# A change to a kernel

A Trainium2 kernel in raw Bass. Each change is traced through the code before it is run; then its result is given, and at the end why.

## The inputs

From the reference program:

~~~python
kernel_name = 'mk_decoder_preln_d1_seqx_r4_75b89a'
~~~

The reference program's inputs, by name, type and shape:

~~~text
x: float32 [4, 512, 512]
ctx_1024: float32 [4, 512, 256]
L0_attn_Wq: float32 [512, 2048]
L0_attn_Wk: float32 [512, 128]
L0_attn_Wv: float32 [512, 128]
L0_attn_Wo: float32 [2048, 512]
L0_xattn_in_proj_w: float32 [512, 256]
L0_xattn_conv_w: float32 [512, 1, 4]
L0_xattn_conv_b: float32 [512]
L0_xattn_x_proj_w: float32 [48, 512]
L0_xattn_dt_proj_w: float32 [512, 16]
L0_xattn_dt_proj_b: float32 [512]
L0_xattn_A_log: float32 [512, 16]
L0_xattn_D: float32 [512]
L0_ffn_gate_w: float32 [32, 512]
L0_ffn_gate_bias: float32 [32]
L0_ffn_fc1_w: float32 [256, 512]
L0_ffn_fc2_w: float32 [512, 256]
L0_ffn_w1: float32 [32, 256, 256]
L0_ffn_w2: float32 [32, 256, 256]
L0_ffn_shared_up_w: float32 [1024, 512]
L0_ffn_shared_down_w: float32 [512, 1024]
~~~

## The kernel

This version passes the check below. Parts that the changes do not touch are left out, as marked.

~~~python
from contextlib import ExitStack
import concourse.bass as bass
from concourse import mybir
F32 = mybir.dt.float32
F32R = mybir.dt.float32r
ACT = mybir.ActivationFunctionType
ALU = mybir.AluOpType
AX_X = mybir.AxisListType.X
P = 128
T = 512
HI, LO = 0, 1
XK_KHI, XK_KLO, XK_ROWS = 8, 9, 10
# ... lines 13 to 16 left out
        self.B, _, self.D = x.shape
# ... lines 18 to 22 left out
        self.ST = T // P
# ... lines 24 to 26 left out
def split_matmul(pe, out, lhs_hi, lhs_lo, rhs_hi, rhs_lo, start, stop):
    pe.matmul(out, lhs_hi, rhs_hi, start=start, stop=False)
    pe.matmul(out, lhs_hi, rhs_lo, start=False, stop=False)
    return pe.matmul(out, lhs_lo, rhs_hi, start=False, stop=stop)
def split_matmuls(pe, out, lhs, rhs):
    n = len(lhs)
    for k in range(n):
        last = split_matmul(pe, out, *lhs[k], *rhs[k], k == 0, k == n - 1)
    return last
def free_semaphores(nc, sems):
    nc.clear_and_free_semaphores(sems)
    nc.all_engine_barrier()
def layer_norm(dve, chain, n0, src, dst, stats, mv, sc, var_ok, std_ok, std_count, done):
    tiles = src.shape[1]
    for s in range(tiles):
        dve.bn_stats(stats[:, s], src[:, s]).then_inc(chain, 1)
    for s in range(tiles):
        dve.wait_ge(chain, n0 + s + 1)
        dve.bn_aggr(mv[:, s], stats[:, s]).then_inc(chain, 1)
    n = n0 + 2 * tiles
    dve.wait_ge(chain, n)
    dve.tensor_scalar(sc[:, 0], mv[:, :, 1], EPS, None, ALU.add).then_inc(var_ok, 1)
    dve.wait_ge(std_ok, std_count)
    dve.reciprocal(sc[:, 2], sc[:, 1]).then_inc(chain, 1)
    dve.wait_ge(chain, n + 1)
    dve.tensor_tensor(sc[:, 3], sc[:, 0], sc[:, 2], ALU.mult).then_inc(chain, 1)
    dve.wait_ge(chain, n + 2)
    dve.tensor_tensor(sc[:, 4], sc[:, 1], sc[:, 3], ALU.add).then_inc(chain, 1)
    dve.wait_ge(chain, n + 3)
    dve.tensor_scalar(sc[:, 3], sc[:, 4], 0.5, None, ALU.mult).then_inc(chain, 1)
    dve.wait_ge(chain, n + 4)
    dve.reciprocal(sc[:, 5], sc[:, 3]).then_inc(chain, 1)
    dve.wait_ge(chain, n + 5)
    for s in range(tiles):
        done(dve.tensor_scalar(dst[:, s], src[:, s], mv[:, s, 0:1], sc[:, 5, s:s + 1], ALU.subtract, ALU.mult))
    return n + 5
def prepare(nc, dm, g, x, ctx_in, Wq, Wk, Wv, Wo, in_proj, conv_w, conv_b, xproj, dtproj, dt_b, a_log, d_skip, scr):
    B, KT, ST, CT, N, R, H, HD = dm.B, dm.KT, dm.ST, dm.CT, dm.N, dm.R, dm.H, dm.HD
    with ExitStack() as ctx:
        sb = lambda n, s, d=F32: ctx.enter_context(nc.sbuf_tensor(n, s, d))
        ps = lambda n: ctx.enter_context(nc.psum_tensor(n, [P, T], F32))
# ... lines 68 to 83 left out
        wo_in = sb("wo_in", [P, H // B, dm.D])
        wo_sp = sb("wo_sp", [P, H // B, 2, dm.D], F32R)
        x_nat = sb("x_nat", [P, ST, T])
        xn = sb("xn", [P, ST, T])
        stats = sb("stats", [P, ST, 6])
        mv = sb("mv", [P, ST, 2])
# ... lines 90 to 96 stand in the diff
        acc = sb("acc", [P, KT, T])
        u = sb("u", [P, KT, T])
        u_kept = sb("u_kept", [P, KT, T])
        wraw, wi_nat = u_kept[:, :, 0:HD * 2], u_kept[:, :, T - dm.C:]
# ... lines 101 to 105 left out
        mam = sb("mam", [P, 3, KT, T])
        tpx = [ps("tpx0"), ps("tpx1")]
        cps, kps, vps, mps = ps("cps"), ps("kps"), ps("vps"), ps("mps")
        xps = [ps("xps0"), ps("xps1")]
# ... lines 110 to 120 stand in the diff
        wo_v = scr.wo.rearrange("(b h) p two f -> b p h two f", b=B)
        wq_v = scr.wq.rearrange("h p two k c -> k two p h c")
        @block.sync
        def _(sp):
            sp.sem_inc(xk_st, 16)
            sp.sem_inc(v_st, 16)
            sp.sem_inc(mam_st, 64)
            sp.sem_inc(bc_st, 32)
            sp.sem_inc(wq_st, 32)
            sp.dma_start(x_nat[:], x[0].rearrange("(s p) f -> p s f", p=P)).then_inc(x_in, 16)
# ... lines 131 to 141 left out
            sp.sem_inc(wo_st, 16)
            sp.sem_inc(kt_st, 16)
            def weights(f):
                sp.wait_ge(wq_st, f * 32 + 32)
                sp.dma_start(wq_in[:], Wq.rearrange("(k p) n -> k p n", p=P)[f]).then_inc(wq_ld, 16)
                sp.wait_ge(wo_st, f * 16 + 16)
                sp.dma_start(wo_in[:], Wo.rearrange("(b h p) f -> b p h f", p=P, b=B)[f]).then_inc(wo_ld, 16)
            def body(g_, f):
                if f == 0:
                    weights(0)
                if f is not None and f + 1 < B:
# ... lines 153 to 155 left out
                    sp.dma_start(x_nat[:], x[f + 1].rearrange("(s p) f -> p s f", p=P)).then_inc(x_in, 16)
                if g_ is not None:
                    sp.wait_ge(xd_ok, g_ + 1)
                    for two in range(2):
                        sp.dma_start(bc_v[g_, two], xdbl[R + two * N:R + (two + 1) * N, :]).then_inc(bc_st, 16)
                if f is not None:
# ... lines 162 to 165 left out
                    sp.dma_start(wq_v[f, LO], wq_lo[:].bitcast(F32).rearrange("p (h c) -> p h c", c=HD))\
                        .then_inc(wq_st, 16)
                    sp.wait_ge(wo_l, f + 1)
                    sp.dma_start(wo_v[f], wo_sp[:].bitcast(F32)).then_inc(wo_st, 16)
                    sp.wait_ge(xk_lo, f * 4 + 4 + 2)
# ... lines 171 to 178 stand in the diff
                    for e in range(KT):
                        sp.wait_ge(dtu_ok, g_ * 4 + e + 1 + 4)
                        sp.wait_ge(y0_ok, g_ * 4 + e + 1 + 4)
                        sp.dma_start(scr.mam[g_, :, :, e], mam[:, :, e]).then_inc(mam_st, 16)
# ... lines 183 to 185 left out
            sp.wait_ge(wo_st, 16 * B + 16)
            sp.wait_ge(mam_st, 64 * B + 64)
            sp.wait_ge(xk_st, 16 * B + 16)
            sp.wait_ge(kt_st, 16 * B + 16)
            sp.wait_ge(v_st, 16 * B + 16)
            sp.wait_ge(bc_st, 32 * B + 32)
        def correct(eng, g_, e):
            eng.wait_ge(lmin, g_ * 4 + e + 1)
            eng.tensor_tensor(ew[:, e], ea[:, e], ew[:, e], ALU.subtract).then_inc(cor_ok, 1)
        def sum_dt(eng, g_, e):
            eng.wait_ge(r_ok, g_ * 4 + e + 1 + 4)
            eng.wait_ge(cor_ok, g_ * 4 + e + 1 + 4)
            eng.wait_ge(mam_st, g_ * 64 + 64)
            eng.tensor_tensor(mam[:, DT, e], vraw[:, e], ew[:, e], ALU.add).then_inc(dt_ok, 1)
# ... lines 200 to 205 left out
        def _(pool):
            pool.sem_inc(cor_ok, 4)
            pool.sem_inc(dt_ok, 4)
            pool.sem_inc(dtu_ok, 4)
# ... lines 210 to 214 left out
            def body(g_, f):
                if f is not None:
                    pool.wait_ge(wq_h, f + 1)
                    pool.tensor_tensor(wq_lo[:], wq_in[:], wq_hi[:].bitcast(F32), ALU.subtract).then_inc(wq_l, 1)
                    pool.wait_ge(wo_h, f + 1)
                    pool.tensor_tensor(wo_sp[:, :, LO], wo_in[:], wo_sp[:, :, HI].bitcast(F32), ALU.subtract)\
                        .then_inc(wo_l, 1)
# ... lines 222 to 230 left out
            def times_u(g_, e):
                pool.wait_ge(dt_ok, g_ * 4 + e + 1 + 4)
                pool.wait_ge(kept, g_ * 4 + e + 1 + 4)
                pool.tensor_tensor(mam[:, DTU, e], mam[:, DT, e], u_kept[:, e], ALU.mult).then_inc(dtu_ok, 1)
            batches(pool, body)
        @block.scalar
        def _(act):
# ... lines 238 to 240 left out
            act.sem_inc(v_sb, 1)
            act.sem_inc(y0_ok, 4)
            act.wait_ge(w_tp, 1)
            act.copy(wi_t[:, 0], tpx[0][:]).then_inc(w_sb, 1)
            act.wait_ge(w_tp, 2)
            act.copy(wi_t[:, 1], tpx[1][:]).then_inc(w_sb, 1)
            act.wait_ge(w_tp, 3)
            act.copy(xp_t[:], cps[:, 0:KT * (R + 2 * N)]).then_inc(w_sb, 1)
            act.wait_ge(w_tp, 4)
            act.copy(dp_t[:], kps[0:R, :]).then_inc(w_sb, 1)
            act.wait_ge(w_in, 160)
            act.activation(alog[:], alog[:], ACT.Exp).then_inc(a_ok, 1)
            def body(g_, f):
                if f is not None:
                    for k in range(CT):
                        act.wait_ge(c_ps, f * 2 + k + 1)
                        act.copy(c_t[:, k], cps[:]).then_inc(ct_ok, 1)
                    act.wait_ge(var_ok, f + 1)
                    act.activation(sc[:, 1], sc[:, 0], ACT.Sqrt).then_inc(std_ok, 1)
                    for e in range(KT):
                        act.wait_ge(x_ps, f * 4 + e + 1)
                        act.wait_ge(conv, f * 16 + 13 + e)
                        act.copy(x_pad[:, e, 3:3 + T], xps[e % 2][:]).then_inc(xpad_ok, 1)
                if g_ is not None:
                    act.wait_ge(m_ps, g_ * 5 + 1 + 5)
                    act.wait_ge(bc_st, g_ * 32 + 32)
                    act.copy(xdbl[:], mps[0:R + 2 * N, :]).then_inc(xd_ok, 1)
                if f is not None:
                    act.wait_ge(wo_ld, f * 16 + 16)
                    act.wait_ge(wo_st, f * 16 + 16)
                    act.copy(wo_sp[:, :, HI], wo_in[:]).then_inc(wo_h, 1)
                    for k in range(KT):
                        if k == 0:
                            act.wait_ge(xk_st, f * 16 + 16)
                        act.wait_ge(tpx_ps, f * 4 + k + 1 + 4)
                        act.copy(xk[:, k], tpx[k % 2][:]).then_inc(xk_hi, 1)
                    for e in range(KT):
                        if e == 0:
                            act.wait_ge(m_ps, f * 5 + 1)
                        act.wait_ge(kept, f * 4 + e + 1)
                        act.wait_ge(conv, f * 16 + 12 + e + 1 + 16)
                        act.activation(u[:, e], acc[:, e], ACT.Silu).then_inc(u_ok, 1)
                if g_ is not None:
                    for e in range(KT):
                        act.wait_ge(av, g_ * 4 + e + 1)
                        act.activation(ea[:, e], ea[:, e], ACT.Exp).then_inc(e_ok, 1)
                    for e in range(KT):
                        act.wait_ge(e_ok, g_ * 4 + e + 1)
                        act.wait_ge(r_ok, g_ * 4 + e + 1)
                        act.activation(el[:, e], ea[:, e], ACT.Ln, bias=1.0).then_inc(l_ok, 1)
                if f is not None:
                    act.wait_ge(k_ps, f + 1)
                    act.wait_ge(kt_st, f * 16 + 16)
                    act.copy(xk[:, XK_KHI], kps[:]).then_inc(k_hi, 1)
                    act.wait_ge(v_ps, f * 2 + 1)
# ... lines 296 to 302 stand in the diff
                        act.wait_ge(kept, g_ * 4 + e + 1 + 4)
                        act.activation(mam[:, Y0, e], u_kept[:, e], ACT.Copy, scale=dsk[:, e:e + 1]).then_inc(y0_ok, 1)
            batches(act, body)
        @block.vector
        def _(dve):
            dve.sem_inc(xk_lo, 2)
            dve.sem_inc(k_lo, 1)
            dve.sem_inc(conv, 16)
# ... lines 311 to 316 stand in the diff
            dve.wait_ge(w_spl, 2)
            dve.tensor_tensor(wk_sp[:, LO], wraw[:, :, 0:HD], wk_sp[:, HI].bitcast(F32), ALU.subtract).then_inc(w_spl, 1)
            dve.tensor_tensor(wv_sp[:, LO], wraw[:, :, HD:2 * HD], wv_sp[:, HI].bitcast(F32),
                              ALU.subtract).then_inc(w_spl, 1)
            dve.wait_ge(a_ok, 1)
            dve.tensor_scalar(g.a_neg[:].rearrange("p n k -> p k n"), alog[:], -1.0, None, ALU.mult).then_inc(a_ok, 1)
            dve.wait_ge(zpad, 1)
            def convolve(f, j):
                for e in range(KT):
                    if j == 0:
                        dve.wait_ge(xpad_ok, f * 4 + e + 1 + 2)
                        dve.wait_ge(u_ok, f * 4 + e + 1)
                        ins = dve.tensor_scalar(acc[:, e], x_pad[:, e, 3:3 + T], cw[:, e, 3:4], cb[:, e:e + 1],
                                                ALU.mult, ALU.add)
                    else:
                        dve.wait_ge(conv, f * 16 + (j - 1) * 4 + e + 1 + 16)
                        ins = dve.scalar_tensor_tensor(acc[:, e], x_pad[:, e, 3 - j:3 - j + T],
                                                       cw[:, e, 3 - j:4 - j], acc[:, e], ALU.mult, ALU.add)
                    ins.then_inc(conv, 1)
            def x_low(f, k):
                dve.wait_ge(xk_hi, f * 4 + k + 1)
                dve.tensor_tensor(xk[:, 4 + k], tpx[k % 2][:], xk[:, k].bitcast(F32), ALU.subtract).then_inc(xk_lo, 1)
            def dt_raw(g_, e):
                dve.wait_ge(m_ps, g_ * 5 + e + 2 + 5)
                dve.wait_ge(dt_ok, g_ * 4 + e + 1)
                dve.tensor_scalar(vraw[:, e], dps[e % 2][:], db[:, e:e + 1], None, ALU.add).then_inc(dv, 1)
            def body(g_, f):
                if f is not None:
                    dve.wait_ge(x_in, f * 16 + 16)
                    dve.wait_ge(tpx_ps, f * 4 + 4)
                    n = layer_norm(dve, chain, 0, x_nat, xn, stats, mv, sc, var_ok, std_ok, f + 1,
                                   lambda ins: ins.then_inc(xn_ok, 1))
                    dve.wait_ge(chain, n)
                    dve.wait_ge(xn_ok, f * 4 + 4)
                    dve.sem_clear(chain)
# ... lines 352 to 357 left out
                if g_ is not None:
                    for e in range(KT):
                        dve.wait_ge(u_ok, g_ * 4 + e + 1 + 4)
                        dve.wait_ge(dtu_ok, g_ * 4 + e + 1)
                        dve.wait_ge(y0_ok, g_ * 4 + e + 1)
                        dve.tensor_copy(u_kept[:, e], u[:, e]).then_inc(kept, 1)
# ... lines 364 to 371 left out
                if g_ is not None:
                    for e in range(KT):
                        dve.wait_ge(dv, g_ * 4 + e + 1 + 1)
                        dve.wait_ge(cor_ok, g_ * 4 + e + 1)
                        dve.scalar_tensor_tensor(ea[:, e], vraw[:, e], -1.0, vraw[:, e], ALU.mult, ALU.min)\
                            .then_inc(av, 1)
                    for e in range(KT):
                        dve.wait_ge(e_ok, g_ * 4 + e + 1)
                        dve.tensor_scalar(ew[:, e], ea[:, e], 1.0, -1.0, ALU.add, ALU.add).then_inc(w_ok, 1)
                    for e in range(KT):
                        dve.wait_ge(l_ok, g_ * 4 + e + 1)
                        dve.wait_ge(w_ok, g_ * 4 + e + 1)
                        dve.tensor_tensor(el[:, e], el[:, e], ew[:, e], ALU.min).then_inc(lmin, 1)
                    for e in range(KT):
                        dve.wait_ge(lmin, g_ * 4 + e + 1)
                        dve.scalar_tensor_tensor(vraw[:, e], vraw[:, e], 0.0, el[:, e], ALU.max, ALU.add).then_inc(r_ok, 1)
                        if f is None:
                            sum_dt(dve, g_, e)
# ... lines 390 to 395 stand in the diff
            pe.sem_inc(tpx_ps, 4)
            pe.sem_inc(m_ps, 5)
            pe.wait_ge(ident1, 1)
# ... lines 399 to 419 left out
            def dt_project(g_, e):
                if e >= 2:
                    pe.wait_ge(dv, g_ * 4 + e)
                pe.matmul(dps[e % 2][:], dp_t[:, e * P:e * P + P], xdbl[0:R, :], start=True, stop=True).then_inc(m_ps, 1)
            def context(g_, f):
                for k in range(CT):
                    if k == 0:
                        if g_ is not None:
                            pe.wait_ge(dv, g_ * 4 + 1)
# ... lines 429 to 439 left out
            def body(g_, f):
                if f is not None:
                    context(g_, f)
                if g_ is not None:
                    pe.wait_ge(u_ok, g_ * 4 + 4 + 4)
                    pe.wait_ge(dv, g_ * 4 + 1)
# ... lines 446 to 448 left out
                    pe.wait_ge(xd_ok, g_ + 1)
# ... lines 450 to 454 left out
                if f is None:
                    return
                pe.wait_ge(xk_lo, f * 4 + 4 + 2)
# ... lines 458 to 464 stand in the diff
                    last = pe.transpose(vps[:, s * P:s * P + P], v_t[:, s * P:s * P + P], ident[:])
                last.then_inc(v_ps, 1)
            batches(pe, body)
def attention_and_scan(nc, dm, g, x, scr):
    B, KT, ST, N, H, HD = dm.B, dm.KT, dm.ST, dm.N, dm.H, dm.HD
    GH = 4
    STEPS = GH * ST
# ... lines 472 to 477 left out
    T_LAG, V_LAG = 5, 6
# ... lines 479 to 483 left out
    FIRST_SCAN = [sum(SCANS[:i]) for i in range(STEPS + 1)]
    with ExitStack() as ctx:
        sb = lambda n, s, d=F32: ctx.enter_context(nc.sbuf_tensor(n, s, d))
        ps = lambda n: ctx.enter_context(nc.psum_tensor(n, [P, T], F32))
        ident = g.ident
# ... lines 489 to 498 stand in the diff
        d_a = sb("d_a", [P, DA, T])
        hb = sb("hb", [P, HB, T])
        bcs = sb("bcs", [P, 2, 2, T])
        nmax = sb("nmax", [P, STEPS])
        rsum = sb("rsum", [P, STEPS])
        rinv = sb("rinv", [P, STEPS])
        qps, ops = ps("qps"), ps("ops")
# ... lines 506 to 514 stand in the diff
        wq_in, bc_in, v_in = several("wq_in", GH), several("bc_in", 2), several("v_in", ST)
        dt_in, y_in, y_st = several("dt_in", KT), several("y_in", KT), several("y_st", KT)
        block = ctx.enter_context(nc.Block())
        @block.sync
        def _(sp):
            def load_xk(b):
                sp.dma_start(xk_s[:, b % 2].bitcast(F32), scr.xk[b]).then_inc(xk_in, 16)
            def load_wq(G):
                sp.dma_start(wq_s[:, G % GH].bitcast(F32), scr.wq[G % H]).then_inc(wq_in[G % GH], 16)
            def load_wo(it):
                h0 = it % TPB * GH
                sp.dma_start(wo_s[:].bitcast(F32), scr.wo[h0:h0 + GH].rearrange("h p two f -> p h two f"))\
                    .then_inc(wo_in, 16)
# ... lines 528 to 530 left out
            def load_dt(b, k):
                sp.dma_start(mam_s[:, DT:DTU + 1, k], scr.mam[b, :, DT:DTU + 1, k]).then_inc(dt_in[k], 16)
            def load_y(b, k):
                sp.dma_start(mam_s[:, Y0, k], scr.mam[b, :, Y0, k]).then_inc(y_in[k], 16)
# ... lines 535 to 541 stand in the diff
            for k in range(KT):
                load_dt(0, k)
            load_wq(1)
            load_bc(1)
# ... lines 546 to 551 left out
            sp.wait_ge(q_ps, 1)
            load_wq(GH)
            load_wo(0)
            sp.dma_start(xa[:], x[0].rearrange("(s p) f -> p s f", p=P)).then_inc(x_in, 16)
            for it in range(TURNS):
                b = it // TPB
                new = it % TPB == 0
                for j in range(GH):
# ... lines 560 to 570 left out
                    if new and j == 1 and b:
                        for t in range(ST):
                            sp.wait_ge(pv, it * STEPS - ST + t + 1 + 2)
# ... lines 574 to 577 left out
                    if G + 1 + GH < B * H:
                        sp.wait_ge(q_ps, G + 2)
                        load_wq(G + 1 + GH)
                    if new and j == 1:
                        if b + 1 < B:
                            if b:
                                sp.wait_ge(s_ps, it * STEPS + 8)
                                sp.wait_ge(xk_in, 16 * (b + 1))
                            load_xk(b + 1)
                    if j == 2 and it:
                        sp.wait_ge(out_ps, it * ST + 4)
                        load_wo(it)
                    if j == 3 and new and b:
                        sp.wait_ge(acc, it * ST + 2)
                        sp.dma_start(scr.x1[b - 1], xa[:]).then_inc(x1_st, 16)
                        sp.wait_ge(x1_st, 16 * b)
                        sp.dma_start(xa[:], x[b].rearrange("(s p) f -> p s f", p=P)).then_inc(x_in, 16)
# ... lines 595 to 597 left out
            sp.wait_ge(acc, TURNS * ST + 2)
# ... lines 599 to 602 left out
        class Turn:
            def __init__(self, it, g4, g16, first=False, final=False, tail=False):
                self.it, self.g4, self.g16, self.first, self.final, self.tail = it, g4, g16, first, final, tail
            def has(self, i):
                return not (self.first and i < 0) and not (self.tail and i >= 0) and not (self.final and i >= STEPS)
        def turns(eng, body):
            body(Turn(0, 0, 0, first=True))
            with eng.Fori(1, TURNS - 1) as it:
                body(Turn(it, eng.snap(it * GH), eng.snap(it * STEPS)))
            body(Turn(TURNS - 1, (TURNS - 1) * GH, (TURNS - 1) * STEPS, final=True))
            body(Turn(TURNS, TURNS * GH, TURNS * STEPS, tail=True))
        @block.tensor
        def _(pe):
            pe.sem_inc(s_ps, 8)
            pe.sem_inc(t_ps, 8)
            pe.sem_inc(pv, 2)
            pe.sem_inc(out_ps, 4)
            def project(u, slot, j, k):
                if k == 0:
                    pe.wait_ge(wq_in[j % GH], (u.it + j // GH) * 16 + 16)
                    pe.wait_ge(q_lo, u.g4 + (j + 1))
                last = split_matmul(pe, qps[:], wq_s[:, j % GH, HI, k], wq_s[:, j % GH, LO, k], xk_s[:, slot, k],
                                    xk_s[:, slot, 4 + k], k == 0, k == KT - 1)
                if k == KT - 1:
                    last.then_inc(q_ps, 1)
            def scores(u, slot, i):
                j, s = divmod(i, ST)
                if s == 0:
                    pe.wait_ge(q_lo, u.g4 + (j + 2))
                pe.wait_ge(p_exp, u.g16 + (i + 1))
                c = slice(s * P, s * P + P)
                split_matmul(pe, sps[s % 2][:], q_s[:, j % 2, HI, c], q_s[:, j % 2, LO, c], xk_s[:, slot, XK_KHI],
                             xk_s[:, slot, XK_KLO], True, True).then_inc(s_ps, 1)
            def transpose(u, i):
# ... lines 637 to 643 stand in the diff
            def values(u, i):
                j, t = i // ST, i % ST
                if j % GH == 0:
# ... lines 647 to 655 stand in the diff
                    pe.wait_ge(wo_in, u.it * 16)
                pe.wait_ge(acc, u.g4 + (s - ST + 1))
                c = slice(s * P, s * P + P)
                split_matmuls(pe, ups[s % 2][:], [(o_s[:, h, HI, c], o_s[:, h, LO, c]) for h in range(GH)],
                              [(wo_s[:, h, HI], wo_s[:, h, LO]) for h in range(GH)]).then_inc(out_ps, 1)
            def body(u):
                if u.first:
                    pe.wait_ge(xk_in, 16)
                    for k in range(KT):
                        project(u, 0, 0, k)
                if not u.tail:
# ... lines 667 to 670 left out
                for i in range(STEPS):
                    if u.has(i):
                        scores(u, slot, i)
                    if u.has(i - T_LAG):
                        transpose(u, i - T_LAG)
                    for j, k in PROJECT.get(i, ()):
                        if u.has(j * ST) and not u.tail:
                            if j == GH and k == 0:
                                pe.wait_ge(xk_in, (u.it + 1) // TPB * 16 + 16)
                            project(u, after if j == GH else slot, j, k)
                    if u.has(i - V_LAG):
                        values(u, i - V_LAG)
                    if not u.first and OUT0 <= i < OUT0 + ST:
                        output(u, i - OUT0)
            turns(pe, body)
# ... lines 686 to 692 stand in the diff
                act.activation(q_s[:, j % 2, HI], qps[:], ACT.Copy, scale=SCALE).then_inc(q_hi, 1)
            def exps(u, i):
                j, s = divmod(i, ST)
                if s == 0:
                    act.wait_ge(t_ps, u.g16 + (i + 4))
# ... lines 698 to 707 stand in the diff
                act.copy(o_s[:, j % GH, HI], ops[:]).then_inc(o_hi, 1)
            def decay(u, k):
                if k < KT:
                    act.wait_ge(dt_in[k], u.it // TPB * 16 + 16)
                act.wait_ge(m_scan, u.g16 + (k + 1))
                n = u.it % TPB * NG + k // KT
                act.activation(d_a[:, k % DA], mam_s[:, DT, k % KT], ACT.Exp,
                               scale=g.a_neg[:, n, k % KT:k % KT + 1]).then_inc(m_da, 1)
# ... lines 716 to 721 stand in the diff
                    if i % ST == V_LAG % ST and u.has(i - V_LAG - ST):
                        o_high(u, (i - V_LAG - ST) // ST)
# ... lines 724 to 737 stand in the diff
                dve.wait_ge(q_hi, u.g4 + (j + 1))
                dve.scalar_tensor_tensor(q_s[:, j % 2, LO], qps[:], SCALE, q_s[:, j % 2, HI].bitcast(F32),
                                         ALU.mult, ALU.subtract).then_inc(q_lo, 1)
# ... lines 741 to 753 stand in the diff
                    .then_inc(o_lo, 1)
            def add_out(u, s):
                if s == 0:
                    dve.wait_ge(x_in, (u.it - 1) // TPB * 16 + 16)
                dve.wait_ge(out_ps, u.g4 + (s + 1))
                dve.wait_ge(acc, u.g4 + (s - ST + 2))
                dve.tensor_tensor(xa[:, s], ups[s % 2][:], xa[:, s], ALU.add).then_inc(acc, 1)
            def scan(u, k):
                dve.wait_ge(m_da, u.g16 + (k + 1))
                dve.wait_ge(m_dbu, u.g16 + (k + 1))
                dve.tensor_tensor_scan(hb[:, k % HB], d_a[:, k % DA], hb[:, k % HB], 0.0, ALU.mult, ALU.add)\
                    .then_inc(m_scan, 1)
            def times_c(u, k):
                dve.wait_ge(m_scan, u.g16 + (k + 1 + DA))
                dve.tensor_tensor(hb[:, k % HB], hb[:, k % HB], bcs[:, k // KT % 2, 1], ALU.mult).then_inc(m_prod, 1)
            def body(u):
# ... lines 770 to 787 stand in the diff
                                times_c(u, k - 1)
                    if not u.first and OUT0 <= i < OUT0 + ST:
                        add_out(u, i - OUT0)
            turns(dve, body)
        @block.gpsimd
        def _(pool):
            pool.sem_inc(m_add, HB)
            def dbu(u, k):
# ... lines 796 to 800 left out
                pool.wait_ge(m_add, u.g16 + (k + 1))
                pool.tensor_tensor(hb[:, k % HB], mam_s[:, DTU, k % KT], bcs[:, n % 2, 0], ALU.mult).then_inc(m_dbu, 1)
            def add_y(u, k):
                if 0 <= k < KT:
                    pool.wait_ge(y_in[k], u.it // TPB * 16 + 16)
                pool.wait_ge(m_prod, u.g16 + (k + 1))
                pool.wait_ge(m_add, u.g16 + (k - KT + 1 + HB))
                y = mam_s[:, Y0, k % KT]
                pool.tensor_tensor(y, y, hb[:, k % HB], ALU.add).then_inc(m_add, 1)
            def body(u):
                for k in range(PIECES):
                    if u.has(k):
                        dbu(u, k)
                    if u.has(k - ADD_LAG):
                        add_y(u, k - ADD_LAG)
            turns(pool, body)
def transposed_weights(nc, dm, g, gate_w, fc1_w, fc2_w, up_w, down_w):
    KT, E, L, S = dm.KT, dm.E, dm.L, dm.S
    LT, SJ = L // P, S // P
    with ExitStack() as ctx:
        sb = lambda n, s, d=F32: ctx.enter_context(nc.sbuf_tensor(n, s, d))
# ... lines 822 to 828 left out
        gt_in, f1_in, f2_in, up_in, dn_in, w_ps, w_hi, w_lo = [
            ctx.enter_context(nc.semaphore("w_" + n)) for n in "gt_in f1_in f2_in up_in dn_in w_ps w_hi w_lo".split()]
        block = ctx.enter_context(nc.Block())
        items = [(gt_in, [gt_n[:, k * P:k * P + P] for k in range(KT)], g.gate_t[:, HI], g.gate_t[:, LO])]
        for i in range(LT):
            items.append((f1_in, [f1_n[:, i, k * P:k * P + P] for k in range(KT)],
                          g.fc1_t[:, HI, :, i * P:i * P + P], g.fc1_t[:, LO, :, i * P:i * P + P]))
            items.append((f2_in, [f2_n[:, k, i * P:i * P + P] for k in range(KT)], g.fc2_t[:, HI, i], g.fc2_t[:, LO, i]))
        for j in range(SJ):
            items.append((up_in, [up_n[:, j, k * P:k * P + P] for k in range(KT)],
                          g.up_t[:, HI, :, j * P:j * P + P], g.up_t[:, LO, :, j * P:j * P + P]))
        for j in range(SJ):
            items.append((dn_in, [dn_n[:, k, j * P:j * P + P] for k in range(KT)], g.dn_t[:, HI, j], g.dn_t[:, LO, j]))
# ... lines 842 to 872 left out
def gate_route_shared(nc, dm, g, gate_bias, scr):
    B, KT, ST, E, L, S = dm.B, dm.KT, dm.ST, dm.E, dm.L, dm.S
# ... lines 875 to 879 left out
    with ExitStack() as ctx:
        sb = lambda n, s, d=F32: ctx.enter_context(nc.sbuf_tensor(n, s, d))
        ps = lambda n: ctx.enter_context(nc.psum_tensor(n, [P, T], F32))
# ... lines 883 to 1209 left out
def routed_experts(nc, dm, g, w1, w2, scr):
    E, I, L, B = dm.E, dm.I, dm.L, dm.B
# ... lines 1212 to 1216 left out
    with ExitStack() as ctx:
        sb = lambda n, s, d=F32: ctx.enter_context(nc.sbuf_tensor(n, s, d))
        ps = lambda n: ctx.enter_context(nc.psum_tensor(n, [P, T], F32))
# ... lines 1220 to 1224 left out
        rc = sb("rc", [P, 2, T])
# ... lines 1226 to 1231 left out
        (wt_ps, w_hi, w_lo, z_ps, r_ok, c_ok, h_ok, hh_ok, hl_ok, y_ps, ye_hi, ye_lo) = [
            ctx.enter_context(nc.semaphore("e_" + n)) for n in names]
# ... lines 1234 to 1343 left out
        def _(dve):
# ... lines 1345 to 1351 left out
            def low(n4, n):
                dve.wait_ge(hh_ok, n4 + (n + 1))
                dve.tensor_tensor(h_s[:, n, LO], hf[:, n], h_s[:, n, HI].bitcast(F32), ALU.subtract).then_inc(hl_ok, 1)
# ... lines 1355 to 1358 left out
            def expert(X, q, half, n2, n4, pair, first):
                for m in range(2):
                    dve.wait_ge(w_hi, n2 + (m + 1))
                    dve.tensor_tensor(w_s[:, q, m, LO], wps[m][:], w_s[:, q, m, HI].bitcast(F32), ALU.subtract)\
# ... lines 1363 to 1369 left out
            def finish(half, X):
                last_tiles(TILES * X - TILES)
                for l in range(LT):
                    for c in range(TC):
                        dve.wait_ge(ye_hi, half * LT * TC + l * TC + c + 1)
                        tok = slice(half * HTOK + c * T, half * HTOK + c * T + T)
                        dve.tensor_tensor(g.yl[:, LO, l, tok], yps[l][c][:], g.yl[:, HI, l, tok].bitcast(F32),
                                          ALU.subtract).then_inc(ye_lo, 1)
            halves(dve, expert, finish)
def routed_output(nc, dm, g, scr, out):
    B, ST, LT = dm.B, dm.ST, dm.L // P
    with ExitStack() as ctx:
        part = ctx.enter_context(nc.sbuf_tensor("part", [P, B, ST, T], F32))
        ops = [ctx.enter_context(nc.psum_tensor(f"o{i}", [P, T], F32)) for i in range(4)]
        o_ps, o_ok, o_st = [ctx.enter_context(nc.semaphore("o_" + n)) for n in "ps ok st".split()]
# ... lines 1385 to 1395 left out
        def _(pe):
            for n in range(B * ST):
                if n >= 4:
                    pe.wait_ge(o_ok, n - 3)
                c = slice(n * P, n * P + P)
                split_matmuls(pe, ops[n % 4][:], [(g.yl[:, HI, l, c], g.yl[:, LO, l, c]) for l in range(LT)],
                              [(g.fc2_t[:, HI, l], g.fc2_t[:, LO, l]) for l in range(LT)]).then_inc(o_ps, 1)
        @block.vector
        def _(dve):
            for n in range(B * ST):
# ... lines 1406 to 1409 left out
                dve.tensor_tensor(part[:, b, s], part[:, b, s], ops[n % 4][:], ALU.add).then_inc(o_ok, 1)
# ... lines 1411 to 1414 left out
def program(nc, a, out):
    dm = Dims(a["x"], a["ctx_1024"], a["L0_attn_Wq"], a["L0_attn_Wk"], a["L0_xattn_in_proj_w"], a["L0_xattn_x_proj_w"],
              a["L0_xattn_dt_proj_w"], a["L0_xattn_A_log"], a["L0_ffn_w1"])
    dm.S = a["L0_ffn_shared_up_w"].shape[0]
    scr = Scratch()
    dram = lambda n, s, d=F32: nc.dram_tensor("s_" + n, s, d, kind="Internal").ap()
# ... lines 1421 to 1427 stand in the diff
    scr.part = dram("part", [dm.B, P, dm.ST, dm.D])
    scr.cw = dram("cw", [dm.E, dm.B * T])
    scr.y = dram("y", [dm.B, P, dm.KT, T])
    with ExitStack() as ctx:
        g = Held()
        g.ident = ctx.enter_context(nc.sbuf_tensor("ident", [P, P], F32))
        g.a_neg = ctx.enter_context(nc.sbuf_tensor("a_neg", [P, dm.N, dm.KT], F32))
# ... lines 1435 to 1471 left out
~~~

## The check

Each version is built for the chip and then run in the instruction-level simulator with its race detector on. The run must end, and the outputs must be finite and agree with the reference within bounds. A version can fail by a data race, a semaphore race, a deadlock, NaN or inf, wrong values, a read of memory that it has not written, or a refusal by the build. The simulator fills memory that was never written with NaN and refuses most reads of bytes that still belong to an earlier tile.

## Change 1, to the kernel above

~~~diff
--- before.py
+++ after.py
@@ -90,7 +90,7 @@
         sc = sb("sc", [P, 6, ST])
         xk = sb("xk", [P, XK_ROWS, T], F32R)
         v_t = sb("v_t", [P, T])
-        v_nat = sb("v_nat", [P, T])
+        v_nat = sb("v_nat", [P, 2, T], F32R)
         c_nat = sb("c_nat", [P, ST, dm.C])
         c_t = sb("c_t", [P, CT, T])
         x_pad = sb("x_pad", [P, KT, T + 4])
@@ -110,11 +110,11 @@
         dps = [mps, cps]
         names = ("w_in wq_ld wq_h wq_l wq_st ident0 ident1 w_tp w_sb w_spl zpad a_ok x_in c_in xn_ok var_ok "
                  "std_ok tpx_ps xk_hi xk_lo k_ps k_hi k_lo v_ps v_sb c_ps ct_ok x_ps xpad_ok conv u_ok m_ps "
-                 "xd_ok dv av e_ok l_ok w_ok r_ok cor_ok dt_ok dtu_ok y0_ok chain xk_st v_st mam_st bc_st lmin wo_ld wo_h wo_l wo_st kt_st kept").split()
+                 "xd_ok dv av e_ok l_ok w_ok r_ok cor_ok dt_ok dtu_ok y0_ok chain xk_st v_st mam_st bc_st lmin wo_ld wo_h wo_l wo_st kt_st kept v_lo").split()
         (w_in, wq_ld, wq_h, wq_l, wq_st, ident0, ident1, w_tp, w_sb, w_spl, zpad, a_ok, x_in, c_in, xn_ok, var_ok,
          std_ok, tpx_ps, xk_hi, xk_lo, k_ps, k_hi, k_lo, v_ps, v_sb, c_ps, ct_ok, x_ps, xpad_ok, conv, u_ok, m_ps,
          xd_ok, dv, av, e_ok, l_ok, w_ok, r_ok, cor_ok, dt_ok, dtu_ok, y0_ok, chain, xk_st, v_st, mam_st,
-         bc_st, lmin, wo_ld, wo_h, wo_l, wo_st, kt_st, kept) = sems = [nc.alloc_semaphore("p_" + n) for n in names]
+         bc_st, lmin, wo_ld, wo_h, wo_l, wo_st, kt_st, kept, v_lo) = sems = [nc.alloc_semaphore("p_" + n) for n in names]
         ctx.callback(free_semaphores, nc, sems)
         block = ctx.enter_context(nc.Block())
         bc_v = scr.bc.rearrange("b n two t -> b two n t")
@@ -171,8 +171,8 @@
                     sp.dma_start(scr.xk[f, :, 0:XK_KHI], xk[:, 0:XK_KHI].bitcast(F32)).then_inc(xk_st, 16)
                     if f + 1 < B:
                         weights(f + 1)
-                    sp.wait_ge(v_sb, f * 2 + 3)
-                    sp.dma_start(scr.v[f], v_nat[:]).then_inc(v_st, 16)
+                    sp.wait_ge(v_lo, f + 2)
+                    sp.dma_start(scr.v[f], v_nat[:].bitcast(F32)).then_inc(v_st, 16)
                     sp.wait_ge(k_lo, f + 2)
                     sp.dma_start(scr.xk[f, :, XK_KHI:XK_ROWS], xk[:, XK_KHI:XK_ROWS].bitcast(F32)).then_inc(kt_st, 16)
                 if g_ is not None:
@@ -296,7 +296,7 @@
                     act.copy(v_t[:], vps[:]).then_inc(v_sb, 1)
                     act.wait_ge(v_ps, f * 2 + 2)
                     act.wait_ge(v_st, f * 16 + 16)
-                    act.copy(v_nat[:], vps[:]).then_inc(v_sb, 1)
+                    act.copy(v_nat[:, HI], vps[:]).then_inc(v_sb, 1)
                 if g_ is not None:
                     act.wait_ge(mam_st, g_ * 64 + 64)
                     for e in range(KT):
@@ -311,6 +311,7 @@
             dve.sem_inc(dv, 1)
             dve.sem_inc(r_ok, 4)
             dve.sem_inc(kept, 4)
+            dve.sem_inc(v_lo, 1)
             dve.wait_ge(w_in, 160)
             dve.tensor_copy(wk_sp[:, HI], wraw[:, :, 0:HD]).then_inc(w_spl, 1)
             dve.tensor_copy(wv_sp[:, HI], wraw[:, :, HD:2 * HD]).then_inc(w_spl, 1)
@@ -390,6 +391,8 @@
                 if f is not None:
                     dve.wait_ge(k_hi, f + 1)
                     dve.tensor_tensor(xk[:, XK_KLO], kps[:], xk[:, XK_KHI].bitcast(F32), ALU.subtract).then_inc(k_lo, 1)
+                    dve.wait_ge(v_sb, f * 2 + 3)
+                    dve.tensor_tensor(v_nat[:, LO], vps[:], v_nat[:, HI].bitcast(F32), ALU.subtract).then_inc(v_lo, 1)
             batches(dve, body)
         @block.tensor
         def _(pe):
@@ -458,7 +461,7 @@
                 rhs = [(xk[:, k], xk[:, 4 + k]) for k in range(KT)]
                 pe.wait_ge(k_lo, f + 1)
                 split_matmuls(pe, kps[:], [(wk_sp[:, HI, k], wk_sp[:, LO, k]) for k in range(KT)], rhs).then_inc(k_ps, 1)
-                pe.wait_ge(v_sb, f * 2 + 1)
+                pe.wait_ge(v_lo, f + 1)
                 split_matmuls(pe, vps[:], [(wv_sp[:, HI, k], wv_sp[:, LO, k]) for k in range(KT)], rhs).then_inc(v_ps, 1)
                 pe.wait_ge(v_sb, f * 2 + 2)
                 for s in range(ST):
@@ -489,10 +492,10 @@
         xk_s = sb("xk_s", [P, 2, XK_ROWS, T], F32R)
         wq_s = sb("wq_s", [P, GH, 2, KT, HD], F32R)
         wo_s = sb("wo_s", [P, GH, 2, dm.D], F32R)
-        v_s = sb("v_s", [P, T])
+        v_s = sb("v_s", [P, 2, T], F32R)
         q_s = sb("q_s", [P, 2, 2, T], F32R)
         p_s = sb("p_s", [P, 2, ST, T])
-        pt_s = sb("pt_s", [P, 2, T])
+        pt_s = sb("pt_s", [P, 2, 2, T], F32R)
         o_s = sb("o_s", [P, GH, 2, T], F32R)
         xa = sb("xa", [P, ST, T])
         mam_s = sb("mam_s", [P, 3, KT, T])
@@ -506,9 +509,9 @@
         sps = [ps("sps0"), ps("sps1")]
         tps = [ps("tps0"), ps("tps1")]
         ups = [ps("ups0"), ps("ups1")]
-        names = ("xk_in wo_in x_in q_ps q_hi q_lo s_ps smax p_exp rc p_nrm t_ps pt_sb pv o_hi o_lo out_ps acc "
+        names = ("xk_in wo_in x_in q_ps q_hi q_lo s_ps smax p_exp rc p_nrm t_ps pt_hi pt_lo pv o_hi o_lo out_ps acc "
                  "m_da m_dbu m_scan m_prod m_add x1_st").split()
-        (xk_in, wo_in, x_in, q_ps, q_hi, q_lo, s_ps, smax, p_exp, rc, p_nrm, t_ps, pt_sb, pv, o_hi, o_lo,
+        (xk_in, wo_in, x_in, q_ps, q_hi, q_lo, s_ps, smax, p_exp, rc, p_nrm, t_ps, pt_hi, pt_lo, pv, o_hi, o_lo,
          out_ps, acc, m_da, m_dbu, m_scan, m_prod, m_add, x1_st) = [
             ctx.enter_context(nc.semaphore("a_" + n)) for n in names]
         several = lambda n, m: [ctx.enter_context(nc.semaphore(f"a_{n}{j}")) for j in range(m)]
@@ -535,7 +538,7 @@
             def store_y(b, k):
                 sp.dma_start(scr.y[b, :, k], mam_s[:, Y0, k]).then_inc(y_st[k], 16)
             def load_v(b, t):
-                sp.dma_start(v_s[:, t * P:t * P + P], scr.v[b, :, t * P:t * P + P]).then_inc(v_in[t], 16)
+                sp.dma_start(v_s[:, :, t * P:t * P + P].bitcast(F32), scr.v[b, :, :, t * P:t * P + P]).then_inc(v_in[t], 16)
             load_wq(0)
             load_xk(0)
             load_bc(0)
@@ -637,7 +640,7 @@
                 j, t = i // ST, i % ST
                 if t == 0:
                     pe.wait_ge(p_nrm, u.g16 + (i + ST))
-                pe.wait_ge(pt_sb, u.g16 + (i + 1))
+                pe.wait_ge(pt_lo, u.g16 + (i + 1))
                 for s in range(ST):
                     last = pe.transpose(tps[t % 2][:, s * P:s * P + P], p_s[:, j % 2, s, t * P:t * P + P], ident[:])
                 last.then_inc(t_ps, 1)
@@ -647,9 +650,10 @@
                     pe.wait_ge(v_in[t], (u.it + j // GH) // TPB * 16 + 16)
                 if t == 0:
                     pe.wait_ge(o_lo, u.g4 + (j + 1))
-                pe.wait_ge(pt_sb, u.g16 + (i + 3))
-                pe.matmul(ops[:], v_s[:, t * P:t * P + P], pt_s[:, t % 2], start=t == 0, stop=t == ST - 1)\
-                    .then_inc(pv, 1)
+                pe.wait_ge(pt_lo, u.g16 + (i + 3))
+                c = slice(t * P, t * P + P)
+                split_matmul(pe, ops[:], v_s[:, HI, c], v_s[:, LO, c], pt_s[:, t % 2, HI], pt_s[:, t % 2, LO],
+                             t == 0, t == ST - 1).then_inc(pv, 1)
             def output(u, s):
                 if s == 0:
                     pe.wait_ge(o_lo, u.g4 + 1)
@@ -686,7 +690,6 @@
         @block.scalar
         def _(act):
             act.sem_inc(p_exp, 2)
-            act.sem_inc(pt_sb, 2)
             def q_high(u, j):
                 act.wait_ge(q_ps, u.g4 + (j + 1))
                 act.wait_ge(s_ps, u.g16 + (j * ST + 4))
@@ -698,10 +701,14 @@
                 act.wait_ge(smax, u.g16 + (i + 1))
                 act.activation(p_s[:, j % 2, s], sps[s % 2][:], ACT.Exp, bias=nmax[:, i:i + 1],
                                accum_out=rsum[:, i:i + 1]).then_inc(p_exp, 1)
-            def pt_out(u, i):
+            def normalise(u, i):
+                act.wait_ge(rc, u.g16 + (i + 1))
+                p = p_s[:, i // ST % 2, i % ST]
+                act.activation(p, p, ACT.Copy, scale=rinv[:, i % STEPS:i % STEPS + 1]).then_inc(p_nrm, 1)
+            def pt_high(u, i):
                 act.wait_ge(t_ps, u.g16 + (i + 1 + 8))
                 act.wait_ge(pv, u.g16 + (i + 1))
-                act.copy(pt_s[:, i % 2], tps[i % 2][:]).then_inc(pt_sb, 1)
+                act.copy(pt_s[:, i % 2, HI], tps[i % 2][:]).then_inc(pt_hi, 1)
             def o_high(u, j):
                 act.wait_ge(out_ps, u.g4 + j // GH * ST + 4)
                 act.wait_ge(pv, u.g16 + (j * ST + ST + 2))
@@ -716,6 +723,8 @@
             def body(u):
                 if u.first:
                     q_high(u, 0)
+                if u.tail:
+                    normalise(u, -1)
                 for i in range(STEPS):
                     if i in Q_OUT and not u.tail and u.has(Q_OUT[i] * ST):
                         q_high(u, Q_OUT[i])
@@ -724,14 +733,17 @@
                     if not u.tail:
                         for k in range(FIRST_SCAN[i], FIRST_SCAN[i + 1]):
                             decay(u, k)
+                        if u.has(i - 1):
+                            normalise(u, i - 1)
                         exps(u, i)
                     if u.has(i - T_LAG):
-                        pt_out(u, i - T_LAG)
+                        pt_high(u, i - T_LAG)
             turns(act, body)
         @block.vector
         def _(dve):
             dve.sem_inc(q_lo, 1)
             dve.sem_inc(o_lo, 1)
+            dve.sem_inc(pt_lo, 2)
             dve.sem_inc(acc, 2)
             dve.sem_inc(m_scan, DA)
             def q_low(u, j):
@@ -741,13 +753,13 @@
             def row_max(u, i):
                 dve.wait_ge(s_ps, u.g16 + (i + 1 + 8))
                 dve.tensor_reduce(nmax[:, i:i + 1], sps[i % 2][:], axis=AX_X, op=ALU.max, negate=True).then_inc(smax, 1)
-            def normalise(u, i):
-                s = i % ST
+            def row_scale(u, i):
                 dve.wait_ge(p_exp, u.g16 + (i + 1 + 2))
                 dve.reciprocal(rinv[:, i % STEPS:i % STEPS + 1], rsum[:, i % STEPS:i % STEPS + 1]).then_inc(rc, 1)
-                dve.wait_ge(rc, u.g16 + (i + 1))
-                dve.tensor_scalar(p_s[:, i // ST % 2, s], p_s[:, i // ST % 2, s], rinv[:, i % STEPS:i % STEPS + 1], None,
-                                  ALU.mult).then_inc(p_nrm, 1)
+            def pt_low(u, i):
+                dve.wait_ge(pt_hi, u.g16 + (i + 1))
+                dve.tensor_tensor(pt_s[:, i % 2, LO], tps[i % 2][:], pt_s[:, i % 2, HI].bitcast(F32), ALU.subtract)\
+                    .then_inc(pt_lo, 1)
             def o_low(u, j):
                 dve.wait_ge(o_hi, u.g4 + (j + 1))
                 dve.tensor_tensor(o_s[:, j % GH, LO], ops[:], o_s[:, j % GH, HI].bitcast(F32), ALU.subtract)\
@@ -770,18 +782,20 @@
                 if u.first:
                     q_low(u, 0)
                 if u.tail:
-                    normalise(u, -1)
+                    row_scale(u, -1)
                     times_c(u, -1)
                 for i in range(STEPS):
                     if i in Q_OUT and not u.tail and u.has(Q_OUT[i] * ST):
                         q_low(u, Q_OUT[i])
                     if not u.tail:
                         row_max(u, i)
+                        if u.has(i - 1):
+                            row_scale(u, i - 1)
                     if i % ST == V_LAG % ST and u.has(i - V_LAG - ST):
                         o_low(u, (i - V_LAG - ST) // ST)
+                    if u.has(i - T_LAG):
+                        pt_low(u, i - T_LAG)
                     if not u.tail:
-                        if u.has(i - 1):
-                            normalise(u, i - 1)
                         for k in range(FIRST_SCAN[i], FIRST_SCAN[i + 1]):
                             scan(u, k)
                             if u.has(k - 1):
@@ -1421,7 +1435,7 @@
     scr.wq = dram("wq", [dm.H, P, 2, dm.KT, dm.HD])
     scr.wo = dram("wo", [dm.H, P, 2, dm.D])
     scr.xk = dram("xk", [dm.B, P, XK_ROWS, T])
-    scr.v = dram("v", [dm.B, P, T])
+    scr.v = dram("v", [dm.B, P, 2, T])
     scr.mam = dram("mam", [dm.B, P, 3, dm.KT, T])
     scr.bc = dram("bc", [dm.B, dm.N, 2, T])
     scr.x1 = dram("x1", [dm.B, P, dm.ST, dm.D])
~~~

### Trace

1. Hunks in order.
- `v_nat` becomes `[P, 2, T]` F32R, 2 KiB more per partition.
- Semaphore `v_lo` is added to the names and the tuple.
- SP stores both halves after `v_lo >= f + 2`.
- ACT writes `v_nat[:, HI]`.
- DVE presets `v_lo` to 1 and writes `v_nat[:, LO]` at the end of its body.
- PE gates `vps` on `v_lo`.
- `v_s` becomes `[P, 2, T]` and `pt_s` `[P, 2, 2, T]`, both F32R.
- `pt_sb` is split into `pt_hi` and `pt_lo`.
- `load_v` moves two halves.
- `transpose` and `values` wait on `pt_lo`; `values` uses `split_matmul`.
- `normalise` moves from DVE to ACT. ACT gets `pt_high`; DVE gets `row_scale` and `pt_low`, placed before the scans.
- `scr.v` gains a dimension of 2.

2. `vps` in `prepare`. At f=0, PE waits `v_lo >= 1`, met by `dve.sem_inc(v_lo, 1)`. The matmuls give `v_ps` 1, ACT copies `v_t` (`v_sb` 2), PE transposes back into `vps` (`v_ps` 2), and ACT writes HI (`v_sb` 3). DVE waits `f * 2 + 3` = 3, subtracts, and `v_lo` is 2. At f=1, PE waits 2; at f=3, DVE waits 9 and PE waits 4. PE's matmuls into the bank follow DVE's read, its transposes follow ACT's `v_t` copy, and DVE's read follows ACT's, so two engines never share the bank at one time. The weight preparation uses `tpx`, `cps` and `kps` in the printed lines, so a preset of 1 opens nothing early there.

3. Is `v_nat` reused too soon? ACT waits `v_st >= f * 16 + 16`, which at f=1 is 32: preset 16 plus the first store. DVE's LO write follows ACT's HI write through `v_sb`, so it inherits that wait. SP waits `v_lo >= f + 2`, and both halves are written by then.

4. Can the new DVE wait form a cycle in `prepare`? It sits after `k_lo`, at the body's end. ACT reaches the V copies after the Exp and Ln of `g_`, which need `av` and `e_ok`, and `av` is issued earlier in DVE's body. The Ln's `r_ok >= g_ * 4 + e + 1` is met by the preset of 4 plus older batches. ACT's `v_st` wait needs SP's previous body, which needs `v_lo` from DVE's previous body. SP already waited on DVE's tail through `k_lo` just after. The Y0 copies come after ACT's V copies and are not needed by DVE in that body before `v_lo`: its `y0_ok` wait is one batch old. No cycle.

5. Operands. `vps` minus `v_nat[:, HI].bitcast(F32)` has one PSUM input and one SBUF input; `tps` minus `pt_s` HI is alike. The Trainium skill's PSUM page says that a VectorE instruction may take at most one tensor input from PSUM, and both keep to that. Outputs are 4-byte. The values matmul takes F32R on both sides. `activation(..., ACT.Copy, scale=[P,1])` has the form of the `dsk` line.

6. Layout. `v_nat` [P,2,512] goes to `scr.v[f]` [P,2,512]. `v_s[:, :, 128 columns]` takes `scr.v[b, :, :, 128 columns]`. `v_s[:, HI, c]` holds the same columns as before. The three products omit only low times low. `start=t == 0` reaches only the first of three, `stop` only the third, and `pv` rises once per `values`.

7. `pt_s` and `tps` counts. `pt_lo` starts at 2. `transpose(0)` needs 1 and `transpose(1)` needs 2, both preset; `transpose(2)` needs 3, i.e. `pt_low(0)`, the reader of `tps[0]`. `values(0)` needs 3, again `pt_low(0)`. `pt_high(2)` needs `pv` 3: preset 2 plus `values(0)`, so slot 0 is free. `pt_low(2)` needs `pt_hi` 3, so it comes after ACT's read of `tps[0]` and after the same slot release. A middle turn adds `u.g16` everywhere. In the tail, i=0..4 handles indices -5..-1, and `values` runs -6..-1.

8. `p_s` and `rinv`. `row_scale(i)` waits `p_exp >= i + 3` (preset 2), so `exps(i)` is done; ACT's `normalise(i)` waits `rc >= i + 1`. That also puts its read of `p_s` after the Exp's completion. `transpose` at t=0 waits `p_nrm >= i + 4`, all four rows. Could `rinv[:, i]` be overwritten while being read? The next turn's `row_scale(i)` waits for that turn's `exps(i)`, issued after the old `normalise(i)` on ACT, which the skill describes as strict FIFO; the old `p_nrm` also passes through PE's transposes and `t_ps`, which that turn's Exps await. For index -1, `-1 // 4 % 2` = 1 and `-1 % 4` = 3: head 3's slot, row 3. The tail calls both `row_scale(u, -1)` and `normalise(u, -1)`.

9. Cross-engine order at step i. ACT: decays, `normalise(i-1)`, `exps(i)`, `pt_high(i-5)`. DVE: `row_max(i)`, `row_scale(i-1)`, `o_low`, `pt_low(i-5)`, scans. PE: `scores(i)`, `transpose(i-5)`, `values(i-6)`.
- `scores(i)` needs `exps(i-2)`.
- `row_scale(i-1)` needs `exps(i-1)`, in ACT's previous step.
- `exps(i)` needs `row_max(i)` and, at s=0, `transpose(i-5)`.
- `transpose(i-5)` needs `pt_low(i-7)` and `normalise(i-2)`, both older.
- `pt_high(i-5)` needs `values(i-7)`, which needs `pt_low(i-7)`.
- At i=10, `values(4)` needs `o_low(0)`, placed before `pt_low(5)` on DVE; it needs `o_high(0)` and `values(3)`, PE step 9.
All edges go backwards.

10. The new edge: DVE's scans of step i wait behind `pt_low(i-5)`, thus behind ACT's decays of step i. `decay(k)` waits `m_scan >= k + 1` with preset DA, i.e. `scan(k - DA)`. Can that scan lie in the same step? Only if a step holds more than DA scans. The `g16` counts put 16 pieces into 16 steps, an average of one; the SCANS and DA lines are left out. No printed line shows a step above DA. The pool's `dbu` does not depend on ACT.

11. Space. Attention grows by 6 KiB. Its printed buffers apart from `d_a` and `hb` come to about 165 KiB with KT=4 and HD=128, leaving about 43 KiB, or 21 tiles of 2 KiB, for DA + HB. The `prepare` total cannot be formed, and its growth is 2 KiB. PSUM in attention stays at 8 banks.

12. Weighing. The riskiest new access is DVE's read of `tps[i % 2]` after ACT's; `pt_hi` orders it and PE's `pt_lo` wait closes the reuse. What remains is the unseen ratio of SCANS to DA and the unseen total in `prepare`. The forecast is that the version should pass.

Verdict before the run: it passes the check (chance of passing: 84 in 100).

### Result

The version passed the check.

## Why change 1 passed

A near version deadlocked:

~~~text
DeadlockException: Deadlock detected!
simulate(): machine quiescent with 30 timeline(s) still parked — deadlock:
  core 0 I-1327: parked on SemWait { wait: SyncWait { sync_type: semaphore, id: 122, ant_name: Some("a_m_prod"), wait_mode: sem_ge_imm, wait_value: Some(4), wait_reg: None }, receive_overhead_ns: 0 }
  core 0 I-1819: parked on SemWait { wait: SyncWait { sync_type: semaphore, id: 113, ant_name: Some("a_pt_lo"), wait_mode: sem_ge_imm, wait_value: Some(3), wait_reg: None }, receive_overhead_ns: 29 }
[cut]
~~~

From that version to this one:

~~~diff
--- before.py
+++ after.py
@@ -790,4 +790,6 @@
                     if not u.tail:
                         row_max(u, i)
+                        if u.has(i - 1):
+                            row_scale(u, i - 1)
                     if i % ST == V_LAG % ST and u.has(i - V_LAG - ST):
                         o_low(u, (i - V_LAG - ST) // ST)
@@ -795,6 +797,4 @@
                         pt_low(u, i - T_LAG)
                     if not u.tail:
-                        if u.has(i - 1):
-                            row_scale(u, i - 1)
                         for k in range(FIRST_SCAN[i], FIRST_SCAN[i + 1]):
                             scan(u, k)
~~~

The change is most exposed at step i, where ACT and DVE wait on each other in both directions. ACT issues `normalise(u, i - 1)`, `exps(u, i)`, then `pt_high(u, i - T_LAG)`. `normalise` waits on `rc` from DVE's `row_scale`, and DVE's `pt_low` waits on `pt_hi` from ACT's `pt_high`. DVE must therefore issue `row_scale(u, i - 1)` before `pt_low(u, i - T_LAG)`, and it does, straight after `row_max(u, i)`. At i=5, `row_scale(4)` waits `p_exp` 7, which is preset 2 plus `exps(0)` to `exps(4)`, all from earlier ACT steps. It raises `rc` to 5, and ACT goes on to `pt_high(0)`.

The near version put `row_scale` after `pt_low`. At i=5 DVE waited in `pt_low(0)` for `pt_hi` 1, ACT waited in `normalise(4)` for `rc` 5, and `row_scale(4)` stood behind `pt_low(0)`. The message fits: `a_pt_lo` parked at 3 means the preset 2 never rose. That is likely `values(0)` on PE, its first wait for 3. `a_m_prod` parked at 4 is SP's wait before `load_bc(2)`, likely starved because DVE never reached its later scans. The cut message names neither `rc` nor `pt_hi`. The rule comes from the code and the message: an engine parked on a wait never issues the increment that stands behind it.

On a chip. No chip run of this version is shown, and a pass in the simulator leaves that open.

The trace in hindsight. The deciding matter belongs to step 9. It set out the right issue order on all three engines, but its list omitted the pair that the near version broke: `normalise(i-1)` on `row_scale(i-1)`, and `pt_low(i-5)` on `pt_high(i-5)`.

Step 9 is false in "All edges go backwards". Both of those waits join instructions of the same step i, as does `exps(i)` on `row_max(i)`, which it listed itself. The order inside the step makes them safe.

Step 12 took the read of `tps` as the riskiest access and missed this cycle. Step 10 is also false in "The pool's `dbu` does not depend on ACT" once indirect waits count: `dbu` waits on `m_add`, which Pool's `add_y` raises after `m_prod`, and that needs DVE's scans and so ACT's decays. Step 10 rested on the left-out SCANS and DA lines, and step 11 had no `prepare` total; the pass settles both doubts.

To carry over. When work moves between two engines so that each waits on the other within one loop step, list the same-step waits in both directions and check, for each such pair of waits, that one of the two engines issues the increment the other needs before its own wait.
